# Attention stage: new placement of look-ahead steps across the four head groups, and RMS statistics of the second layer moved to the scalar engine

A Trainium2 kernel in raw Bass, reviewed for correctness before it was run.

## The reference

~~~python
import numpy as np
import jax
import jax.numpy as jnp
def _softmax(x, axis=-1):
    return jax.nn.softmax(x, axis=axis)
def _gelu(x):
    return jax.nn.gelu(x, approximate=True)
def _silu(x):
    return jax.nn.silu(x)
def _sigmoid(x):
    return jax.nn.sigmoid(x)
def _layernorm(x, axis=-1, eps=1e-05):
    m = jnp.mean(x, axis=axis, keepdims=True)
    v = jnp.var(x, axis=axis, keepdims=True)
    return (x - m) / jnp.sqrt(v + eps)
def _scatter_add(tgt, idx, src, axis=0):
    return tgt.at[idx].add(src)
def _segment_sum(src, seg, n):
    return jax.ops.segment_sum(src, seg, n)
kernel_name = 'mk_cond_seq_d2_seqx_r2_f11f21'
def setup_inputs(seed: int=0):
    np.random.seed(seed)
    _w = jnp.asarray
    def _rec_inputs():
        import jax
        import jax.numpy as jnp
        _rk = jax.random.key(seed)
        x = -0.0002928 + 1 * jax.random.normal(jax.random.fold_in(_rk, 1), (8, 512, 512), jnp.float32)
        _lenS = 512 - jax.random.randint(jax.random.fold_in(_rk, 7), (8,), 0, max(1, 512 // 4) + 1, jnp.int32)
        _lenS2 = 512 - jax.random.randint(jax.random.fold_in(_rk, 8), (8,), 0, max(1, 512 // 4) + 1, jnp.int32)
        cond_1024 = 0.000887014 + 1.03683 * jax.random.normal(jax.random.fold_in(_rk, 11), (8, 512), jnp.float32)
        fside_BxSx3_0 = jax.random.uniform(jax.random.fold_in(_rk, 12), (8, 512, 3), jnp.float32, 0.0, 0.999943)
        return (x, cond_1024, fside_BxSx3_0)
    x, cond_1024, fside_BxSx3_0 = _rec_inputs()
    def _L0_cond_setup():
        import jax, jax.numpy as jnp
        import numpy as np
        DIM = 512
        HEADS = 16
        HIDDEN = 2048
        EPS = 1e-05
        def _ln(h):
            mu = jnp.mean(h, axis=-1, keepdims=True)
            var = jnp.var(h, axis=-1, keepdims=True)
            return (h - mu) / jnp.sqrt(var + EPS)
        key = jax.random.key(seed)
        ks = jax.random.split(key, 11)
        B, N, D, H = (2, 1024, DIM, HIDDEN)
        s = lambda fan: 1.0 / np.sqrt(fan)
        return {'x': jax.random.normal(ks[0], (B, N, D), jnp.float32), 'c': jax.random.normal(ks[1], (B, D), jnp.float32), 'w_qkv': jax.random.normal(ks[2], (D, 3 * D), jnp.float32) * s(D), 'w_proj': jax.random.normal(ks[3], (D, D), jnp.float32) * s(D), 'b_proj': jax.random.normal(ks[4], (D,), jnp.float32) * 0.01, 'w_fc1': jax.random.normal(ks[5], (D, H), jnp.float32) * s(D), 'b_fc1': jax.random.normal(ks[6], (H,), jnp.float32) * 0.01, 'w_fc2': jax.random.normal(ks[7], (H, D), jnp.float32) * s(H), 'b_fc2': jax.random.normal(ks[8], (D,), jnp.float32) * 0.01, 'w_ada': jax.random.normal(ks[9], (D, 6 * D), jnp.float32) * s(D), 'b_ada': jax.random.normal(ks[10], (6 * D,), jnp.float32) * 0.01}
    _L0_cond_all = _L0_cond_setup()
    _L0_cond_in = {k: v for k, v in _L0_cond_all.items() if k in ('w_qkv', 'w_proj', 'b_proj', 'w_fc1', 'b_fc1', 'w_fc2', 'b_fc2', 'w_ada', 'b_ada')}
    del _L0_cond_all
    def _L1_cond_setup():
        import jax, jax.numpy as jnp
        import numpy as np
        HID = 512
        HEADS = 16
        HEAD_DIM = HID // HEADS
        ROPE_DIM = HEAD_DIM // 6 * 6
        HALF = ROPE_DIM // 3 // 2
        SWIGLU_HID = int(2 * (HID * 4) / 3)
        EPS = 1e-06
        THETA = 10000.0
        def rmsnorm(x, w, eps=EPS):
            xf = x.astype(jnp.float32)
            v = jnp.mean(xf * xf, axis=-1, keepdims=True)
            return w * (xf * jax.lax.rsqrt(v + eps)).astype(x.dtype)
        def modulate(x, shift, scale):
            return x * (1.0 + scale) + shift
        def rope_freqs():
            return 1.0 / THETA ** (jnp.arange(HALF, dtype=jnp.float32) / HALF)
        def apply_rope3d(q, k, positions):
            freqs = rope_freqs()
            ang = positions[..., :, None] * freqs
            ang = ang.reshape(ang.shape[0], ang.shape[1], -1)
            cos = jnp.cos(ang)[:, :, None, :]
            sin = jnp.sin(ang)[:, :, None, :]
            def rot(t):
                B, N, H, D = t.shape
                tr = t.reshape(B, N, H, D // 2, 2)
                t0, t1 = (tr[..., 0], tr[..., 1])
                out = jnp.stack([t0 * cos - t1 * sin, t0 * sin + t1 * cos], axis=-1)
                return out.reshape(B, N, H, D)
            return (rot(q), rot(k))
        key = jax.random.key(seed)
        ks = jax.random.split(key, 12)
        B, N = (2, 1024)
        s = 0.02
        return {'x': jax.random.normal(ks[0], (B, N, HID), jnp.float32), 'c': jax.random.normal(ks[1], (B, HID), jnp.float32), 'positions': jax.random.uniform(ks[2], (B, N, 3), jnp.float32), 'norm1_w': jnp.ones((HID,), jnp.float32), 'qkv_w': jax.random.normal(ks[3], (3 * HID, HID), jnp.float32) * s, 'q_norm_w': jnp.ones((HEAD_DIM,), jnp.float32), 'k_norm_w': jnp.ones((HEAD_DIM,), jnp.float32), 'proj_w': jax.random.normal(ks[4], (HID, HID), jnp.float32) * s, 'proj_b': jnp.zeros((HID,), jnp.float32), 'norm2_w': jnp.ones((HID,), jnp.float32), 'w1': jax.random.normal(ks[5], (SWIGLU_HID, HID), jnp.float32) * s, 'w3': jax.random.normal(ks[6], (SWIGLU_HID, HID), jnp.float32) * s, 'w2': jax.random.normal(ks[7], (HID, SWIGLU_HID), jnp.float32) * s, 'ada_w': jax.random.normal(ks[8], (6 * HID, HID), jnp.float32) * s, 'ada_b': jnp.zeros((6 * HID,), jnp.float32)}
    _L1_cond_all = _L1_cond_setup()
    _L1_cond_in = {k: v for k, v in _L1_cond_all.items() if k in ('norm1_w', 'qkv_w', 'q_norm_w', 'k_norm_w', 'proj_w', 'proj_b', 'norm2_w', 'w1', 'w3', 'w2', 'ada_w', 'ada_b')}
    del _L1_cond_all
    return {'x': x, 'cond_1024': cond_1024, 'fside_BxSx3_0': fside_BxSx3_0, 'L0_cond_w_qkv': _L0_cond_in['w_qkv'], 'L0_cond_w_proj': _L0_cond_in['w_proj'], 'L0_cond_b_proj': _L0_cond_in['b_proj'], 'L0_cond_w_fc1': _L0_cond_in['w_fc1'], 'L0_cond_b_fc1': _L0_cond_in['b_fc1'], 'L0_cond_w_fc2': _L0_cond_in['w_fc2'], 'L0_cond_b_fc2': _L0_cond_in['b_fc2'], 'L0_cond_w_ada': _L0_cond_in['w_ada'], 'L0_cond_b_ada': _L0_cond_in['b_ada'], 'L1_cond_norm1_w': _L1_cond_in['norm1_w'], 'L1_cond_qkv_w': _L1_cond_in['qkv_w'], 'L1_cond_q_norm_w': _L1_cond_in['q_norm_w'], 'L1_cond_k_norm_w': _L1_cond_in['k_norm_w'], 'L1_cond_proj_w': _L1_cond_in['proj_w'], 'L1_cond_proj_b': _L1_cond_in['proj_b'], 'L1_cond_norm2_w': _L1_cond_in['norm2_w'], 'L1_cond_w1': _L1_cond_in['w1'], 'L1_cond_w3': _L1_cond_in['w3'], 'L1_cond_w2': _L1_cond_in['w2'], 'L1_cond_ada_w': _L1_cond_in['ada_w'], 'L1_cond_ada_b': _L1_cond_in['ada_b']}
def reference(x, cond_1024, fside_BxSx3_0, L0_cond_w_qkv, L0_cond_w_proj, L0_cond_b_proj, L0_cond_w_fc1, L0_cond_b_fc1, L0_cond_w_fc2, L0_cond_b_fc2, L0_cond_w_ada, L0_cond_b_ada, L1_cond_norm1_w, L1_cond_qkv_w, L1_cond_q_norm_w, L1_cond_k_norm_w, L1_cond_proj_w, L1_cond_proj_b, L1_cond_norm2_w, L1_cond_w1, L1_cond_w3, L1_cond_w2, L1_cond_ada_w, L1_cond_ada_b):
    import jax
    import jax.numpy as jnp
    def _L0_cond_ref(x, c, w_qkv, w_proj, b_proj, w_fc1, b_fc1, w_fc2, b_fc2, w_ada, b_ada):
        import jax, jax.numpy as jnp
        import numpy as np
        DIM = 512
        HEADS = 16
        HIDDEN = 2048
        EPS = 1e-05
        def _ln(h):
            mu = jnp.mean(h, axis=-1, keepdims=True)
            var = jnp.var(h, axis=-1, keepdims=True)
            return (h - mu) / jnp.sqrt(var + EPS)
        B, N, D = x.shape
        hd = D // HEADS
        scale = hd ** (-0.5)
        mod = jax.nn.silu(c) @ w_ada + b_ada
        shift_msa, scale_msa, gate_msa, shift_mlp, scale_mlp, gate_mlp = jnp.split(mod, 6, axis=1)
        h = _ln(x) * (1.0 + scale_msa[:, None, :]) + shift_msa[:, None, :]
        qkv = (h @ w_qkv).reshape(B, N, 3, HEADS, hd)
        q = qkv[:, :, 0].transpose(0, 2, 1, 3)
        k = qkv[:, :, 1].transpose(0, 2, 1, 3)
        v = qkv[:, :, 2].transpose(0, 2, 1, 3)
        attn = jax.nn.softmax(jnp.einsum('bhqd,bhkd->bhqk', q, k) * scale, axis=-1)
        o = jnp.einsum('bhqk,bhkd->bhqd', attn, v).transpose(0, 2, 1, 3).reshape(B, N, D)
        o = o @ w_proj + b_proj
        x = x + gate_msa[:, None, :] * o
        h2 = _ln(x) * (1.0 + scale_mlp[:, None, :]) + shift_mlp[:, None, :]
        m = jax.nn.gelu(h2 @ w_fc1 + b_fc1, approximate=False) @ w_fc2 + b_fc2
        return x + gate_mlp[:, None, :] * m
    def _L1_cond_ref(x, c, positions, norm1_w, qkv_w, q_norm_w, k_norm_w, proj_w, proj_b, norm2_w, w1, w3, w2, ada_w, ada_b):
        import jax, jax.numpy as jnp
        import numpy as np
        HID = 512
        HEADS = 16
        HEAD_DIM = HID // HEADS
        ROPE_DIM = HEAD_DIM // 6 * 6
        HALF = ROPE_DIM // 3 // 2
        SWIGLU_HID = int(2 * (HID * 4) / 3)
        EPS = 1e-06
        THETA = 10000.0
        def rmsnorm(x, w, eps=EPS):
            xf = x.astype(jnp.float32)
            v = jnp.mean(xf * xf, axis=-1, keepdims=True)
            return w * (xf * jax.lax.rsqrt(v + eps)).astype(x.dtype)
        def modulate(x, shift, scale):
            return x * (1.0 + scale) + shift
        def rope_freqs():
            return 1.0 / THETA ** (jnp.arange(HALF, dtype=jnp.float32) / HALF)
        def apply_rope3d(q, k, positions):
            freqs = rope_freqs()
            ang = positions[..., :, None] * freqs
            ang = ang.reshape(ang.shape[0], ang.shape[1], -1)
            cos = jnp.cos(ang)[:, :, None, :]
            sin = jnp.sin(ang)[:, :, None, :]
            def rot(t):
                B, N, H, D = t.shape
                tr = t.reshape(B, N, H, D // 2, 2)
                t0, t1 = (tr[..., 0], tr[..., 1])
                out = jnp.stack([t0 * cos - t1 * sin, t0 * sin + t1 * cos], axis=-1)
                return out.reshape(B, N, H, D)
            return (rot(q), rot(k))
        B, N, C = x.shape
        H, D = (HEADS, HEAD_DIM)
        mod = (c @ ada_w.T + ada_b)[:, None, :]
        sh_msa, sc_msa, g_msa, sh_mlp, sc_mlp, g_mlp = jnp.split(mod, 6, axis=-1)
        h = modulate(rmsnorm(x, norm1_w), sh_msa, sc_msa)
        qkv = (h @ qkv_w.T).reshape(B, N, 3, H, D)
        q, k, v = (qkv[:, :, 0], qkv[:, :, 1], qkv[:, :, 2])
        q = rmsnorm(q, q_norm_w)
        k = rmsnorm(k, k_norm_w)
        q_r, k_r = apply_rope3d(q[..., :ROPE_DIM], k[..., :ROPE_DIM], positions)
        q = jnp.concatenate([q_r, q[..., ROPE_DIM:]], axis=-1)
        k = jnp.concatenate([k_r, k[..., ROPE_DIM:]], axis=-1)
        scale = D ** (-0.5)
        attn = jnp.einsum('bnhd,bmhd->bhnm', q, k) * scale
        attn = jax.nn.softmax(attn, axis=-1)
        o = jnp.einsum('bhnm,bmhd->bnhd', attn, v).reshape(B, N, C)
        o = o @ proj_w.T + proj_b
        x = x + g_msa * o
        h2 = modulate(rmsnorm(x, norm2_w), sh_mlp, sc_mlp)
        ff = jax.nn.silu(h2 @ w1.T) * (h2 @ w3.T) @ w2.T
        x = x + g_mlp * ff
        return x
    x = _L0_cond_ref(x, cond_1024, L0_cond_w_qkv, L0_cond_w_proj, L0_cond_b_proj, L0_cond_w_fc1, L0_cond_b_fc1, L0_cond_w_fc2, L0_cond_b_fc2, L0_cond_w_ada, L0_cond_b_ada)
    x = _L1_cond_ref(x, cond_1024, fside_BxSx3_0, L1_cond_norm1_w, L1_cond_qkv_w, L1_cond_q_norm_w, L1_cond_k_norm_w, L1_cond_proj_w, L1_cond_proj_b, L1_cond_norm2_w, L1_cond_w1, L1_cond_w3, L1_cond_w2, L1_cond_ada_w, L1_cond_ada_b)
    return x
_drawn_inputs = setup_inputs
def setup_inputs(seed=0):
    import zlib
    import numpy as np
    out = dict(_drawn_inputs(seed))
    spreads = {'L1_cond_norm1_w': (1.0, 0.6),
     'L1_cond_q_norm_w': (1.0, 0.6),
     'L1_cond_k_norm_w': (1.0, 0.6),
     'L1_cond_proj_b': (0.0, 0.1),
     'L1_cond_norm2_w': (1.0, 0.6),
     'L1_cond_ada_b': (0.0, 0.388)}
    factors = {'fside_BxSx3_0': 8.0,
     'L0_cond_b_proj': 8.0,
     'L0_cond_b_fc1': 8.0,
     'L0_cond_b_fc2': 8.0,
     'L0_cond_b_ada': 4.454}
    for name, (base, spread) in spreads.items():
        noise = np.random.default_rng([zlib.crc32(name.encode()), seed]).standard_normal(out[name].shape)
        drawn = base * np.exp(spread * noise) if base else spread * noise
        out[name] = jnp.asarray(drawn.astype(out[name].dtype))
    for name, factor in factors.items():
        out[name] = (out[name] * factor).astype(out[name].dtype)
    return out
~~~

## The kernel before

This version passed the check below.

Parts that the change does not touch are left out, as marked.

~~~python
from contextlib import ExitStack
import numpy as np
import concourse.bass as bass
from concourse import mybir
F32 = mybir.dt.float32
F32R = mybir.dt.float32r
ALU = mybir.AluOpType
ACT = mybir.ActivationFunctionType
AX = mybir.AxisListType
ds = bass.ds
P = 128
B, N, D = 8, 512, 512
HEADS = 16
HD = D // HEADS
TT = N // P
DC = D // P
GH = P // HD
NG = HEADS // GH
HID = (2048, 1365)
EPS = (1e-5, 1e-6)
PAIRS = HD // 2
KROWS = 3 * HD
AROWS = KROWS + 2
SCALE = float(HD) ** -0.5
TWO_PI = 6.283185307179586
PI_A, PI_B = 6.28125, 0.0019350051879882812
PI_C = TWO_PI - PI_A - PI_B
ROUND = 12582912.0
class Banks:
    def __init__(self, before, per, now, b):
        count = lambda uses, bank: sum(1 for _, k in uses if k == bank)
        self.opening = b is None
# ... lines 33 to 52 left out
class Stage:
    def __init__(self, nc, ctx, name, banks, sems):
        self.nc = nc
        self.name = name
        self.bank = [ctx.enter_context(nc.psum_tensor(f"{name}_bank{i}", [P, 512], F32)) for i in range(banks)]
        self.sem = {s: ctx.enter_context(nc.semaphore(f"{name}_{s}")) for s in sems}
    def __getitem__(self, s):
        return self.sem[s]
def over_sequences(eng, body, before=None):
    if before is not None:
        before()
# ... lines 64 to 71 left out
def modulation_stage(nc, dram, mod_rows, modT, ident):
    with ExitStack() as ctx:
        sb = lambda n, s, d=F32: ctx.enter_context(nc.sbuf_tensor(n, s, d))
# ... lines 75 to 132 left out
        def _(dve):
            dve.wait_ge(st["b_in"], 64)
            for l in range(2):
                dve.wait_ge(st["filled"], l + 1)
                for j in range(6):
                    dve.tensor_tensor(rows[:, l, j * D:(j + 1) * D],
                                      st.bank[2 * l + j // 4][32 * (j % 4):32 * (j % 4) + B, :],
                                      bias[:, l, j * D:(j + 1) * D], ALU.add).then_inc(st["rows_ready"], 1)
            dve.wait_ge(st["turned"], 2)
            dve.tensor_copy(modT[:].rearrange("p l k b -> p (l k b)"), st.bank[4][:, 0:2 * 16 * B])
# ... lines 143 to 151 left out
class WeightLoader:
    def __init__(self, nc, ctx, name, slots, pieces):
        self.slots, self.pieces = slots, pieces
        self.sem = {s: ctx.enter_context(nc.semaphore(f"{name}_w_{s}")) for s in
# ... lines 156 to 174 left out
    def ready(self, eng, i):
        eng.wait_ge(self.sem["low_done"], i + 1)
def norm_stats(dve, l, x, stats, mv, t):
    dve.bn_stats(stats[:, t, :], x[:, t, :])
    dve.drain()
    dve.bn_aggr(mv[:, t, :], stats[:, t, :])
def norm_power_input(dve, l, mv, power_in, eps):
    dve.drain()
    if l == 0:
        return dve.tensor_scalar(power_in[:, :], mv[:, :, 1], eps, None, ALU.add)
    dve.tensor_tensor(power_in[:, :], mv[:, :, 0], mv[:, :, 0], ALU.mult)
    dve.drain()
    return dve.scalar_tensor_tensor(out=power_in[:, :], in0=power_in[:, :], scalar=eps, in1=mv[:, :, 1],
                                    op0=ALU.add, op1=ALU.add)
def norm_apply(dve, l, x, mv, rstd, t):
    if l == 0:
        return dve.tensor_scalar(x[:, t, :], x[:, t, :], mv[:, t, 0:1], rstd[:, t:t + 1], ALU.subtract, ALU.mult)
    return dve.tensor_scalar(x[:, t, :], x[:, t, :], rstd[:, t:t + 1], None, ALU.mult)
def attention_opening(l):
    s = [("t", c) for c in range(DC)]
    if l == 1:
        s.append(("tables",))
        for i in range(8):
            s += [("Q", i), ("rope", i)]
        s += [("rope", 8), ("rope", 9)]
    s += [("q", NG), ("k", NG)]
    for t in range(TT):
        s += [("v", t), ("max", NG, t)]
    return s + [("q", NG + 1), ("m", NG), ("k", NG + 1)]
def attention_steps(l, last):
    s = []
    for g in range(NG):
        more = g + 1 < NG or not last
        after = g + 2 < NG or not last
        maxima = lambda a, e: (a, e) if more else (0, 0)
        def ahead(*steps):
            if not last:
                s.extend(steps)
        def query(i):
            ahead(("Q", i), ("rope", i))
        s.append(("s", g, 0, 0, (0, 0)))
        if g > 0:
            s.append(("norm", g - 1, 0))
        s.append(("s", g, 0, 1, (0, 0)))
        if g == 2 - l:
            ahead(("t", 2), ("t", 3))
        if after and (l == 0 or g < 2):
            s.append(("q", g + 2))
        if g > 0:
            s.append(("norm", g - 1, 1))
        if g == 0:
            s.append(("gate_bias",))
        if l == 1 and g == 1:
            ahead(("tables",))
            query(0)
        s.append(("s", g, 1, 0, maxima(0, 3)))
        if g == 0:
            ahead(("stats", 0))
        s.append(("s", g, 1, 1, maxima(3, 6)))
        if g == 0:
            ahead(("stats", 1))
        if l == 1 and g in (1, 2, 3):
            query((1, 4, 7)[g - 1])
        if g > 0:
            s.append(("split_o", g - 1))
        s.append(("s", g, 2, 0, maxima(6, 9)))
        if g == 0:
            ahead(("stats", 2))
        s.append(("s", g, 2, 1, maxima(9, 12)))
        if g == 0:
            ahead(("stats", 3), ("power",))
        if l == 1 and g in (1, 2):
            query((2, 5)[g - 1])
        if l == 1 and g == 3:
            ahead(("rope", 8))
        if g == NG - 1:
            s.append(("residual",))
        s.append(("s", g, 3, 0, maxima(12, 14)))
        if g == 1 - l:
            ahead(("apply", 0), ("apply", 1))
        s.append(("s", g, 3, 1, maxima(14, 16)))
        if g == 1 - l:
            ahead(("apply", 2), ("apply", 3))
        if more:
            s.append(("m", g + 1))
        if after and not (l == 0 or g < 2):
            s.append(("q", g + 2))
        if after:
            s.append(("k", g + 2))
        if g == 1 - l:
            ahead(("t", 0), ("t", 1))
        if l == 1 and g in (1, 2):
            query((3, 6)[g - 1])
        if l == 1 and g == 3:
            ahead(("rope", 9))
        s.append(("values", g))
    s += [("sums", NG - 1), ("norm", NG - 1, 0), ("norm", NG - 1, 1)]
    if not last:
        s += [("v", t) for t in range(TT)]
    return s + [("p", t) for t in range(TT)]
def uses_of(steps):
    return [(s, i % 2) for i, s in enumerate(x for x in steps if x[0] in ("q", "k", "v", "m", "t", "p", "Q"))]
def attention_stage(nc, l, dram, x_in, x_out, mod_rows, modT, ident):
    nm = f"att{l}"
    with ExitStack() as ctx:
        sb = lambda n, s, d=F32: ctx.enter_context(nc.sbuf_tensor(f"{nm}_{n}", s, d))
        w_high, w_low = sb("w_high", [P, DC, 3 * D], F32R), sb("w_low", [P, DC, 3 * D], F32R)
        p_high, p_low = sb("p_high", [P, DC, D], F32R), sb("p_low", [P, DC, D], F32R)
        ones = sb("ones", [P, HD])
        minus_half = sb("minus_half", [P, HEADS])
        keys, queries = sb("keys", [AROWS, 2, GH, N], F32R), sb("queries", [AROWS, 2, GH, N], F32R)
        x = sb("x", [P, TT, D])
        h_full = sb("h_full", [P, N])
        h_high, h_low = sb("h_high", [P, DC, N], F32R), sb("h_low", [P, DC, N], F32R)
        qk_high, qk_low = sb("qk_high", [P, 2, N], F32R), sb("qk_low", [P, 2, N], F32R)
        values = sb("values", [P, TT, D])
        probs = sb("probs", [P, 2, GH, N])
        o_high, o_low = sb("o_high", [P, DC, N], F32R), sb("o_low", [P, DC, N], F32R)
        tmp2 = sb("tmp2", [P, 2, D])
        gate, gate_bias = sb("gate", [P, D]), sb("gate_bias", [P, D])
        row_max = sb("row_max", [P, 2, GH * TT])
        max_high, max_low = sb("max_high", [GH * TT, P], F32R), sb("max_low", [GH * TT, P], F32R)
        stats, mv = sb("stats", [P, TT, 6]), sb("mv", [P, TT, 2])
        power_in, rstd, x_shift = sb("power_in", [P, TT]), sb("rstd", [P, TT]), sb("x_shift", [P, TT])
        if l == 1:
            cos_t, sin_t = sb("cos_t", [P, B * TT, PAIRS]), sb("sin_t", [P, B * TT, PAIRS])
            w_turn = sb("w_turn", [P, 2, PAIRS, 2])
            w_swap = sb("w_swap", [P, 2, PAIRS, 2])
            qk_nat = sb("qk_nat", [P, 2, TT, N])
            turn, swap = sb("turn", [P, TT, 2, PAIRS, 2]), sb("swap", [P, TT, 2, PAIRS, 2])
            squares = h_full
            turned, swapped = sb("turned", [P, N]), sb("swapped", [P, N])
            ssum, sinv = sb("ssum", [P, 2, HEADS]), sb("sinv", [P, 2, HEADS])
            room = values[:].rearrange("p t n -> p (t n)")
            n_ang = B * TT * 15
            angle, turns, part = (room[:, i * n_ang:(i + 1) * n_ang] for i in range(3))
            pos = room[:, 3 * n_ang:3 * n_ang + B * TT * 3].rearrange("p (t a) -> p t a", a=3)
            freqs = room[:, 3 * n_ang + 96:3 * n_ang + 101]
            wrow = room[:, 3 * n_ang + 104:3 * n_ang + 104 + 2 * HD].rearrange("p (s a e) -> p s a e", s=2, e=2)
        st = Stage(nc, ctx, nm, 8, [
            "filled", "free0", "free1", "max_filled", "max_free", "score_filled", "exp_done", "pv_done", "o_read",
            "o_ready", "high_done", "max_high_done", "stacked0", "stacked1", "rows0", "rows1", "x_loaded",
            "power_ready", "rstd_ready", "x_normed", "h_full_done", "h_ready", "res_loaded", "gate_loaded",
            "x_done", "stored", "noted", "consts", "o_inverse", "o_scaled", "o_high_done"]
            + ["nat_done", "sum_ready", "inv_ready", "scaled", "swap_done", "roped", "tables_ready",
               "tab_in", "tab_reduced", "tab_sin", "tab_ready"] * l)
        gen, mxb, scb = st.bank[0:2], st.bank[2:4], st.bank[4:6]
        o_acc, s_acc = st.bank[6], st.bank[7]
        before = uses_of(attention_opening(l))
        per = uses_of(attention_steps(l, False))
        def banks_for(b, last):
            return Banks(before, per, uses_of(attention_steps(l, last)), b)
        wv = dram[f"w_qkv{l}"].rearrange("(c p) n -> p c n", p=P)
        blocks = [(wv[:, :, i * D:(i + 1) * D], w_high[:, :, i * D:(i + 1) * D], w_low[:, :, i * D:(i + 1) * D])
                  for i in range(3)]
        blocks.append((dram[f"w_proj{l}"].rearrange("(c p) n -> p c n", p=P), p_high[:], p_low[:]))
        weights = WeightLoader(nc, ctx, nm, [probs[:, i, :, :].rearrange("p h n -> p (h n)") for i in range(2)], blocks)
        block = ctx.enter_context(nc.Block())
        @block.tensor
        def _(pe):
            def claim(u, key):
                pe.wait_ge(st[f"free{u.bank(key)}"], u.freed_before(key))
                return gen[u.bank(key)]
            def split_product(out, terms):
# ... lines 339 to 342 left out
                return mm
            def run(b, steps, u):
                opening = u.opening
                def max_products(g, first, end):
# ... lines 347 to 374 left out
                for step in steps:
# ... lines 376 to 406 left out
                    elif kind in ("q", "k"):
                        gi = step[1] % NG
                        half, a = gi // 2, ("q", "k").index(kind) * 256 + (gi % 2) * P
                        if kind == "q" and gi % 2 == 0:
                            pe.wait_ge(st["roped"], b * 8 + (5 + 8 if gi == 0 else 9))
                        g = claim(u, step)
                        for t in range(TT):
# ... lines 414 to 432 left out
                    elif kind == "s":
                        gi, kt, half, (a, e) = step[1:]
                        if kt == 0 and half == 0:
                            pe.wait_ge(st[f"rows{gi % 2}"], b * 64 + (32 * (gi // 2) + 32))
                        if a == 0 and e > 0:
                            stacked(gi + 1)
                        for i in range(2):
                            score_product(gi, kt, 2 * half + i)
                            max_products(gi + 1, min(a + i, e), min(a + i + 1, e))
                        if kt and half == 0:
                            values_product(gi, kt - 1)
                        elif kt:
                            sums_product(gi, kt - 1)
                        elif gi and half == 0:
                            sums_product(gi - 1, TT - 1)
                        max_products(gi + 1, min(a + 2, e), e)
# ... lines 449 to 467 left out
            pe.wait_ge(st["consts"], 1)
            run(-1, attention_opening(l), Banks(before, per, None, None))
            weights.ready(pe, 3)
            over_sequences(pe, lambda b, last: run(b, attention_steps(l, last), banks_for(b, last)))
        @block.scalar
        def _(act):
            def run(b, steps, u):
                opening = u.opening
                def take_output(gi):
                    if gi == 0:
                        act.wait_ge(st["x_done"], b * TT + 2)
                    else:
                        act.wait_ge(st["o_ready"], b * 8 + 2 * gi)
                    act.wait_ge(st["pv_done"], b * 16 + (4 * gi + 4 + 2))
                    act.activation(tmp2[:, 1, :], o_acc[:], ACT.Copy).then_inc(st["o_read"], 1)
                for step in steps:
                    kind = step[0]
                    if kind in ("t", "Q", "q", "k", "v", "m"):
                        g = gen[u.bank(step)]
                        freed = st[f"free{u.bank(step)}"]
                        act.wait_ge(st["filled"], u.filled(step))
                    if kind == "t":
                        c = step[1]
                        act.wait_ge(st["h_ready"], b * DC + (DC + c + 1))
                        if l == 1 and c == 0:
                            act.wait_ge(st["sum_ready"], b * 8 + 9)
                        act.activation(h_full[:], g[:], ACT.Identity, bias=modT[:, l, c, ds(b + 1, 1)],
                                       scale=modT[:, l, 4 + c, ds(b + 1, 1)]).then_inc(freed, 1)
                        act.drain()
                        act.activation(h_high[:, c, :], h_full[:], ACT.Copy).then_inc(st["h_full_done"], 1)
                    elif kind == "apply":
                        t = step[1]
                        if t == 0:
                            act.wait_ge(st["rstd_ready"], b + 2)
                        if l == 0:
                            ins = act.activation(x[:, t, :], x[:, t, :], ACT.Identity, bias=x_shift[:, t:t + 1],
                                                 scale=rstd[:, t:t + 1])
                        else:
                            ins = act.activation(x[:, t, :], x[:, t, :], ACT.Copy, scale=rstd[:, t:t + 1])
                        ins.then_inc(st["x_normed"], 1)
                    elif kind == "Q":
                        half, t = divmod(step[1], TT)
                        act.activation(qk_nat[:, half, t, :], g[:], ACT.Copy).then_inc(st["nat_done"], 1)
                        act.wait_ge(st["sum_ready"], b * 8 + (8 + step[1] + 1))
                        act.activation(squares[:], g[:], ACT.Square).then_inc(freed, 1)
                    elif kind in ("q", "k"):
                        i = ("q", "k").index(kind)
                        if not opening or step[1] > NG:
                            act.wait_ge(st[f"stacked{(step[1] - 1) % 2}"], b * 192 + (96 * ((step[1] - 1) // 2) + 96))
                        act.activation(qk_high[:, i, :], g[:], ACT.Copy).then_inc(st["high_done"], 1)
# ... lines 518 to 522 left out
                    elif kind == "s":
# ... lines 524 to 526 left out
                        for h in (2 * half, 2 * half + 1):
                            act.wait_ge(st["score_filled"], b * 64 + (16 * gi + 4 * kt + h + 1))
                            act.activation(probs[:, kt % 2, h, :], scb[h % 2][:], ACT.Exp, scale=SCALE
                                           ).then_inc(st["exp_done"], 1)
                        if kt == 0 and half == 1 and gi:
                            take_output(gi - 1)
                    elif kind == "split_o":
                        gi = step[1]
                        act.wait_ge(st["o_scaled"], b * (NG - 1) + (gi + 1))
                        act.activation(o_high[:, gi, :], tmp2[:, 1, :], ACT.Copy).then_inc(st["o_high_done"], 1)
                    elif kind == "sums":
                        take_output(step[1])
            act.sem_inc(st["h_ready"], 1)
            if l == 1:
                act.sem_inc(st["sum_ready"], 1)
                for k, out in enumerate((sin_t, cos_t)):
                    act.wait_ge(st["tab_reduced"], k + 1)
                    act.activation(out[:, :, 0:15], part.rearrange("p (t f) -> p t f", f=15), ACT.Sin
                                   ).then_inc(st["tab_sin"], 1)
            run(-1, [("apply", t) for t in range(TT)], Banks(before, per, None, None))
            weights.high(act, 0)
            steps = attention_opening(l)
            u = Banks(before, per, None, None)
            run(-1, steps[0:DC], u)
            for i in range(1, len(blocks)):
                weights.high(act, i)
            run(-1, steps[DC:], u)
            weights.ready(act, len(blocks) - 1)
            over_sequences(act, lambda b, last: run(b, attention_steps(l, last), banks_for(b, last)))
        @block.vector
        def _(dve):
            def run(b, steps, u):
                def maxima(g, first, end):
                    for n in range(first, end):
                        i, qt = divmod(n, TT)
                        dve.wait_ge(st["max_filled"], b * 64 + (16 * g + n + 1))
                        dve.tensor_reduce(row_max[:, g % 2, n:n + 1], mxb[qt % 2][:], AX.X, ALU.max
                                          ).then_inc(st["max_free"], 1)
                for step in steps:
# ... lines 566 to 569 left out
                    if kind == "t":
                        c = step[1]
                        dve.wait_ge(st["h_full_done"], b * DC + (DC + c + 1))
                        dve.tensor_tensor(h_low[:, c, :], h_full[:], h_high[:, c, :].bitcast(F32), ALU.subtract
                                          ).then_inc(st["h_ready"], 1)
                    elif kind == "rope":
                        i = step[1]
                        if i < 8:
                            key = ("Q", i)
                            dve.wait_ge(st[f"free{u.bank(key)}"], u.released(key))
                            dve.tensor_reduce(ssum[:, i % 2, :], squares[:].rearrange("p (h d) -> p h d", d=HD),
                                              AX.X, ALU.add)
                            dve.drain()
                            dve.tensor_scalar(ssum[:, i % 2, :], ssum[:, i % 2, :], 1.0 / HD, EPS[1], ALU.mult, ALU.add
                                              ).then_inc(st["sum_ready"], 1)
                        if i >= 2:
                            half, t = divmod(i - 2, TT)
                            dve.wait_ge(st["swap_done"], b * 8 + (8 + i - 1))
                            apart = lambda v: v.rearrange("p (r h d) -> p r h d", r=4, d=HD)
                            dve.tensor_tensor(qk_nat[:, half, t, :].rearrange("p (r d h) -> p r h d", r=4, d=HD),
                                              apart(turned[:]), apart(swapped[:]), ALU.add).then_inc(st["roped"], 1)
                            dve.drain()
                        if 1 <= i < 9:
                            half, t = divmod(i - 1, TT)
                            nat = qk_nat[:, half, t, :]
                            dve.wait_ge(st["inv_ready"], b * 8 + (8 + i))
                            dve.tensor_tensor(nat.rearrange("p (h d) -> p h d", d=HD), nat.rearrange("p (h d) -> p h d", d=HD),
                                              sinv[:, (i - 1) % 2, :].unsqueeze(2).to_broadcast([P, HEADS, HD]), ALU.mult
                                              ).then_inc(st["scaled"], 1)
                            dve.drain()
                            dve.tensor_tensor(turned[:].rearrange("p (s h d) -> p s h d", s=2, d=HD),
                                              nat.rearrange("p (s h d) -> p s h d", s=2, d=HD),
                                              turn[:, t, :, :, :].rearrange("p s a e -> p s (a e)").unsqueeze(2)
                                              .to_broadcast([P, 2, HEADS // 2, HD]), ALU.mult)
                            dve.drain()
                    elif kind in ("q", "k"):
# ... lines 606 to 609 left out
                    elif kind == "m":
                        gi = step[1]
                        dve.wait_ge(st["max_high_done"], b * NG + (gi + 1))
                        dve.scalar_tensor_tensor(out=max_low[:], in0=g[0:GH * TT, 0:P], scalar=-1.0,
                                                 in1=max_high[:].bitcast(F32), op0=ALU.mult,
                                                 op1=ALU.subtract).then_inc(freed, 1)
                    elif kind == "max":
                        maxima(step[1], TT * step[2], TT * step[2] + TT)
                    elif kind == "s":
                        maxima(step[1] + 1, *step[4])
                    elif kind == "norm":
                        gi, a = step[1], step[2] * (N // 2)
                        cols = slice(a, a + N // 2)
                        if gi == 0:
                            dve.wait_ge(st["x_done"], b * TT + 2)
                        else:
                            dve.wait_ge(st["o_ready"], b * 8 + 2 * gi)
                        dve.wait_ge(st["pv_done"], b * 16 + (4 * gi + 4 + 2))
                        dve.reciprocal(tmp2[:, 0, cols], s_acc[:, cols]).then_inc(st["o_inverse"], 1)
                        if gi < NG - 1:
                            continue
                        dve.drain()
                        dve.wait_ge(st["o_read"], b * NG + (gi + 2))
                        dve.tensor_tensor(tmp2[:, 1, cols], tmp2[:, 1, cols], tmp2[:, 0, cols], ALU.mult)
                        dve.drain()
                        dve.tensor_copy(o_high[:, gi, cols], tmp2[:, 1, cols])
                        dve.drain()
                        dve.tensor_tensor(o_low[:, gi, cols], tmp2[:, 1, cols], o_high[:, gi, cols].bitcast(F32),
                                          ALU.subtract).then_inc(st["o_ready"], 1)
                    elif kind == "stats":
                        if step[1] == 0:
                            dve.wait_ge(st["x_loaded"], b * 16 + 32)
                        norm_stats(dve, l, x, stats, mv, step[1])
                    elif kind == "power":
                        if l == 0:
                            dve.drain()
                            dve.tensor_scalar(x_shift[:], mv[:, :, 0], -1.0, None, ALU.mult)
                        norm_power_input(dve, l, mv, power_in, EPS[l]).then_inc(st["power_ready"], 1)
                    elif kind == "p":
                        t = step[1]
                        if t == 0:
                            dve.drain()
                            dve.wait_ge(st["gate_loaded"], b * 32 + 32)
                        dve.wait_ge(st["filled"], u.filled(step))
                        dve.wait_ge(st["x_done"], b * TT + (t + 1))
                        dve.tensor_tensor(tmp2[:, t % 2, :], g[:], gate[:], ALU.mult).then_inc(freed, 1)
            dve.sem_inc(st["x_done"], 2)
            if l == 1:
                dve.sem_inc(st["roped"], 1)
                dve.wait_ge(st["tab_in"], 64)
                dve.tensor_copy(w_turn[:], wrow)
                dve.tensor_copy(w_swap[:, :, :, 1], wrow[:, :, :, 0])
                dve.tensor_scalar(w_swap[:, :, :, 0], wrow[:, :, :, 1], -1.0, None, ALU.mult)
                dve.memset(cos_t[:, :, 15:16], 1.0)
                dve.memset(sin_t[:, :, 15:16], 0.0)
                dve.tensor_tensor(angle.rearrange("p (t a f) -> p t a f", a=3, f=5),
                                  pos.unsqueeze(3).to_broadcast([P, B * TT, 3, 5]),
                                  freqs.unsqueeze(1).unsqueeze(1).to_broadcast([P, B * TT, 3, 5]), ALU.mult)
                for k, shift in enumerate((0.0, 0.25)):
                    dve.drain()
                    if k == 1:
                        dve.wait_ge(st["tab_sin"], 1)
                    dve.tensor_scalar(turns, angle, 1.0 / TWO_PI, shift, ALU.mult, ALU.add)
                    dve.drain()
                    dve.tensor_scalar(turns, turns, ROUND, None, ALU.add)
                    dve.drain()
                    dve.tensor_scalar(turns, turns, -ROUND, None, ALU.add)
                    dve.drain()
                    dve.scalar_tensor_tensor(out=part, in0=turns, scalar=-PI_A, in1=angle, op0=ALU.mult, op1=ALU.add)
                    for piece in (PI_B, PI_C):
                        dve.drain()
                        dve.scalar_tensor_tensor(out=part, in0=turns, scalar=-piece, in1=part,
                                                 op0=ALU.mult, op1=ALU.add)
                    dve.drain()
                    dve.tensor_scalar(part, part, TWO_PI * shift, 3.1415925, ALU.add, ALU.min)
                    dve.drain()
                    dve.tensor_scalar(part, part, -3.1415925, None, ALU.max).then_inc(st["tab_reduced"], 1)
                dve.drain().then_inc(st["tab_ready"], 1)
            run(-1, [("stats", t) for t in range(TT)] + [("power",)], None)
            weights.low(dve, 0)
            steps = attention_opening(l)
            u = Banks(before, per, None, None)
            run(-1, steps[0:DC], u)
            for i in range(1, len(blocks)):
                weights.low(dve, i)
            run(-1, steps[DC:], u)
            over_sequences(dve, lambda b, last: run(b, attention_steps(l, last), banks_for(b, last)))
        @block.gpsimd
        def _(pool):
            def run(b, steps, u):
                for step in steps:
                    kind = step[0]
                    if kind == "tables":
                        wait_and_note(pool, st["roped"], b * 8 + (8 + 1), st["noted"])
                        for table, w, trig in ((turn, w_turn, cos_t), (swap, w_swap, sin_t)):
                            for s in range(2):
                                for e in range(2):
                                    pool.tensor_tensor(table[:, :, s, :, e], trig[:, ds(b * TT + TT, TT), :],
                                                       w[:, s, :, e].unsqueeze(1).to_broadcast([P, TT, PAIRS]),
                                                       ALU.mult).then_inc(st["tables_ready"], 1)
                        wait_and_note(pool, st["tables_ready"], b * 8 + 16, st["noted"])
                    elif kind == "rope":
                        i = step[1]
                        if i < 8:
                            wait_and_note(pool, st["sum_ready"], b * 8 + (8 + i + 2), st["noted"])
                            pool.tensor_tensor(sinv[:, i % 2, :], ssum[:, i % 2, :], minus_half[:], ALU.pow
                                               ).then_inc(st["inv_ready"], 1)
                        if 1 <= i < 9:
                            half, t = divmod(i - 1, TT)
                            nat = qk_nat[:, half, t, :].rearrange("p (s h a e) -> p s h a e", s=2, e=2, a=PAIRS)
                            out = swapped[:].rearrange("p (s h a e) -> p s h a e", s=2, e=2, a=PAIRS)
                            wait_and_note(pool, st["scaled"], b * 8 + (8 + i), st["noted"])
                            for s in range(2):
                                for e in range(2):
                                    mult = pool.tensor_tensor(
                                        out[:, s, :, :, e], nat[:, s, :, :, 1 - e],
                                        swap[:, t, s, :, e].unsqueeze(1).to_broadcast([P, HEADS // 2, PAIRS]),
                                        ALU.mult)
                            mult.then_inc(st["swap_done"], 1)
                    elif kind == "power":
                        wait_and_note(pool, st["power_ready"], b + 2, st["noted"])
                        root = pool.tensor_tensor(rstd[:], power_in[:], minus_half[:, 0:TT], ALU.pow)
                        if l == 0:
# ... lines 733 to 776 left out
        def _(sp):
            def run(b, steps, u):
                for step in steps:
                    kind = step[0]
# ... lines 781 to 807 left out
            def body(b, last):
                wait_and_note(sp, st["stored"], b * 64 + 16, st["noted"])
                if not last:
                    sp.dma_start(x[:], seq_view(x_in, b + 1)).then_inc(st["x_loaded"], 16)
                else:
                    sp.dma_start(x[:], seq_view(x_in, b)).then_inc(st["res_loaded"], 16)
# ... lines 814 to 818 left out
            sp.sem_inc(st["stored"], 16)
            sp.dma_start(x[:], seq_view(x_in, 0)).then_inc(st["x_loaded"], 16)
            weights.load(sp)
            run(-1, attention_opening(l), Banks(before, per, None, None))
# ... lines 823 to 849 left out
def mlp_stage(nc, l, dram, x_in, x_out, mod_rows, modT, ident):
# ... lines 851 to 854 left out
    with ExitStack() as ctx:
        sb = lambda n, s, d=F32: ctx.enter_context(nc.sbuf_tensor(f"{nm}_{n}", s, d))
# ... lines 857 to 1015 left out
        def _(dve):
# ... lines 1017 to 1030 left out
            def first():
                dve.wait_ge(st["x_loaded"], 16)
                for t in range(TT):
                    norm_stats(dve, l, x, stats, mv, t)
                norm_power_input(dve, l, mv, power_in, EPS[l]).then_inc(st["power_ready"], 1)
                dve.wait_ge(st["rstd_ready"], 1)
                for t in range(TT):
                    norm_apply(dve, l, x, mv, rstd, t).then_inc(st["x_normed"], 1)
                low_h(0)
                for i in range(len(pieces)):
                    weights.low(dve, i)
            def body(b, last):
                u = banks_for(b, last)
                for step in mlp_steps(l, last):
# ... lines 1045 to 1058 left out
                    elif kind == "stats":
                        if step[1] == 0:
                            dve.wait_ge(st["x_loaded"], b * 16 + 32)
                        norm_stats(dve, l, x, stats, mv, step[1])
                    elif kind == "power":
                        norm_power_input(dve, l, mv, power_in, EPS[l]).then_inc(st["power_ready"], 1)
                    elif kind == "apply":
                        if step[1] == 0:
                            dve.wait_ge(st["rstd_ready"], b + 2)
                        norm_apply(dve, l, x, mv, rstd, step[1]).then_inc(st["x_normed"], 1)
                    elif kind == "split":
                        low_h(b + 1)
# ... lines 1071 to 1083 left out
        def _(pool):
            def power(n):
                wait_and_note(pool, st["power_ready"], n + 1, st["noted"])
                pool.tensor_tensor(rstd[:], power_in[:], minus_half[:], ALU.pow).then_inc(st["rstd_ready"], 1)
            def body(b, last):
                for step in mlp_steps(l, last):
# ... lines 1090 to 1113 left out
        def _(sp):
            def first():
                sp.sem_inc(st["stored"], 16)
                sp.dma_start(x[:], seq_view(x_in, 0)).then_inc(st["x_loaded"], 16)
                weights.load(sp)
                if l == 0:
                    sp.dma_start(hid_bias[:], dram["b_fc1"]).then_inc(st["bias_loaded"], 16)
                sp.wait_ge(st["filled"], DC)
            def body(b, last):
                wait_and_note(sp, st["stored"], b * 64 + 16, st["noted"])
                if not last:
                    sp.dma_start(x[:], seq_view(x_in, b + 1)).then_inc(st["x_loaded"], 16)
                else:
                    sp.dma_start(x[:], seq_view(x_in, b)).then_inc(st["res_loaded"], 16)
# ... lines 1128 to 1143 left out
def build_program(nc, dram, out):
    mod_rows = nc.dram_tensor("mod_rows", [2, B, 6 * D], F32).ap()
    mid = [nc.dram_tensor(f"x_mid{i}", [B, N, D], F32).ap() for i in range(3)]
    with ExitStack() as ctx:
        ident = ctx.enter_context(nc.sbuf_tensor("ident", [P, P], F32))
        modT = ctx.enter_context(nc.sbuf_tensor("modT", [P, 2, 4 * DC, B], F32))
# ... lines 1150 to 1154 left out
def kernel(**inputs):
# ... lines 1156 to 1165 left out
    arrays = {
# ... lines 1167 to 1179 left out
        "freqs": np.tile((1.0 / np.float32(10000.0) ** (np.arange(5, dtype=np.float32) / np.float32(5)))
# ... lines 1181 to 1184 left out
    dram = {k: nc.dram_tensor(f"in_{k}", v.shape, mybir.dt.from_np(v.dtype), kind="ExternalInput").ap()
            for k, v in arrays.items()}
    out = nc.dram_tensor("out_0", (B, N, D), F32, kind="ExternalOutput").ap()
# ... lines 1188 to 1191 left out
~~~

## The change

The change spreads the next sequence's preparation (statistics, normalisation, transposes, Q products, rope steps) and the row-maximum work more evenly over the score steps, so that the tensor engine waits less. In layer 1 the vector engine no longer runs `bn_stats`. The scalar engine squares each token tile with an accumulator output into `square_sum`, and the vector engine turns that into `power_in` with one `tensor_scalar`. All four layer-1 transposes now sit at the end of group 0, the eight Q steps fill groups 1 and 2, and the last rope step moves behind the final normalisation.

~~~diff
--- before.py
+++ after.py
@@ -212,64 +212,69 @@
                 s.extend(steps)
         def query(i):
             ahead(("Q", i), ("rope", i))
         s.append(("s", g, 0, 0, (0, 0)))
+        if g == 2 and l == 0:
+            ahead(("t", 2))
         if g > 0:
             s.append(("norm", g - 1, 0))
         s.append(("s", g, 0, 1, (0, 0)))
-        if g == 2 - l:
-            ahead(("t", 2), ("t", 3))
-        if after and (l == 0 or g < 2):
-            s.append(("q", g + 2))
+        if g == 2 and l == 0:
+            ahead(("t", 3))
         if g > 0:
             s.append(("norm", g - 1, 1))
         if g == 0:
             s.append(("gate_bias",))
-        if l == 1 and g == 1:
+        if g == 1 and l == 1:
             ahead(("tables",))
-            query(0)
-        s.append(("s", g, 1, 0, maxima(0, 3)))
-        if g == 0:
-            ahead(("stats", 0))
-        s.append(("s", g, 1, 1, maxima(3, 6)))
-        if g == 0:
-            ahead(("stats", 1))
-        if l == 1 and g in (1, 2, 3):
-            query((1, 4, 7)[g - 1])
+        s.append(("s", g, 1, 0, maxima(0, 2)))
+        if after and (l == 0 or g < 2):
+            s.append(("q", g + 2))
+        if l == 1 and g in (1, 2):
+            query(4 * g - 4)
+        s.append(("s", g, 1, 1, maxima(2, 5)))
         if g > 0:
             s.append(("split_o", g - 1))
-        s.append(("s", g, 2, 0, maxima(6, 9)))
-        if g == 0:
+        if l == 1 and g == 0:
+            ahead(("stats", 0), ("stats", 1))
+        s.append(("s", g, 2, 0, maxima(5, 8)))
+        if l == 1 and g in (1, 2):
+            query(4 * g - 3)
+        if l == 1 and g == 0:
             ahead(("stats", 2))
-        s.append(("s", g, 2, 1, maxima(9, 12)))
-        if g == 0:
+        s.append(("s", g, 2, 1, maxima(8, 11)))
+        if l == 1 and g == 0:
             ahead(("stats", 3), ("power",))
-        if l == 1 and g in (1, 2):
-            query((2, 5)[g - 1])
-        if l == 1 and g == 3:
-            ahead(("rope", 8))
         if g == NG - 1:
             s.append(("residual",))
-        s.append(("s", g, 3, 0, maxima(12, 14)))
+        if l == 0 and g == 1:
+            ahead(("apply", 0), ("apply", 1))
+        s.append(("s", g, 3, 0, maxima(11, 14)))
+        if l == 1 and g in (1, 2):
+            query(4 * g - 2)
         if g == 1 - l:
-            ahead(("apply", 0), ("apply", 1))
+            ahead(*[("apply", t) for t in ((2, 3) if l == 0 else range(TT))])
         s.append(("s", g, 3, 1, maxima(14, 16)))
-        if g == 1 - l:
-            ahead(("apply", 2), ("apply", 3))
         if more:
             s.append(("m", g + 1))
+        if l == 0 and g == 0:
+            ahead(("stats", 0), ("stats", 1), ("stats", 2))
         if after and not (l == 0 or g < 2):
             s.append(("q", g + 2))
         if after:
             s.append(("k", g + 2))
+        if l == 0 and g == 0:
+            ahead(("stats", 3), ("power",))
         if g == 1 - l:
-            ahead(("t", 0), ("t", 1))
+            ahead(*[("t", c) for c in ((0, 1) if l == 0 else range(DC))])
         if l == 1 and g in (1, 2):
-            query((3, 6)[g - 1])
+            query(4 * g - 1)
         if l == 1 and g == 3:
-            ahead(("rope", 9))
+            ahead(("rope", 8))
         s.append(("values", g))
     s += [("sums", NG - 1), ("norm", NG - 1, 0), ("norm", NG - 1, 1)]
+    if l == 1 and not last:
+        s.append(("rope", 9))
     if not last:
         s += [("v", t) for t in range(TT)]
     return s + [("p", t) for t in range(TT)]
 def uses_of(steps):
@@ -301,8 +306,9 @@
             w_turn = sb("w_turn", [P, 2, PAIRS, 2])
             w_swap = sb("w_swap", [P, 2, PAIRS, 2])
             qk_nat = sb("qk_nat", [P, 2, TT, N])
             turn, swap = sb("turn", [P, TT, 2, PAIRS, 2]), sb("swap", [P, TT, 2, PAIRS, 2])
+            square_sum = sb("square_sum", [P, TT])
             squares = h_full
             turned, swapped = sb("turned", [P, N]), sb("swapped", [P, N])
             ssum, sinv = sb("ssum", [P, 2, HEADS]), sb("sinv", [P, 2, HEADS])
             room = values[:].rearrange("p t n -> p (t n)")
@@ -315,9 +321,9 @@
             "filled", "free0", "free1", "max_filled", "max_free", "score_filled", "exp_done", "pv_done", "o_read",
             "o_ready", "high_done", "max_high_done", "stacked0", "stacked1", "rows0", "rows1", "x_loaded",
             "power_ready", "rstd_ready", "x_normed", "h_full_done", "h_ready", "res_loaded", "gate_loaded",
             "x_done", "stored", "noted", "consts", "o_inverse", "o_scaled", "o_high_done"]
-            + ["nat_done", "sum_ready", "inv_ready", "scaled", "swap_done", "roped", "tables_ready",
+            + ["nat_done", "sum_ready", "inv_ready", "scaled", "swap_done", "roped", "tables_ready", "squared",
                "tab_in", "tab_reduced", "tab_sin", "tab_ready"] * l)
         gen, mxb, scb = st.bank[0:2], st.bank[2:4], st.bank[4:6]
         o_acc, s_acc = st.bank[6], st.bank[7]
         before = uses_of(attention_opening(l))
@@ -494,8 +500,15 @@
                         act.activation(h_full[:], g[:], ACT.Identity, bias=modT[:, l, c, ds(b + 1, 1)],
                                        scale=modT[:, l, 4 + c, ds(b + 1, 1)]).then_inc(freed, 1)
                         act.drain()
                         act.activation(h_high[:, c, :], h_full[:], ACT.Copy).then_inc(st["h_full_done"], 1)
+                    elif kind == "stats" and l == 1:
+                        t = step[1]
+                        if t == 0:
+                            act.wait_ge(st["x_loaded"], b * 16 + 32)
+                            act.wait_ge(st["sum_ready"], b * 8 + 9)
+                        act.activation(squares[:], x[:, t, :], ACT.Square, accum_out=square_sum[:, t:t + 1]
+                                       ).then_inc(st["squared"], 1)
                     elif kind == "apply":
                         t = step[1]
                         if t == 0:
                             act.wait_ge(st["rstd_ready"], b + 2)
@@ -542,9 +555,9 @@
                 for k, out in enumerate((sin_t, cos_t)):
                     act.wait_ge(st["tab_reduced"], k + 1)
                     act.activation(out[:, :, 0:15], part.rearrange("p (t f) -> p t f", f=15), ACT.Sin
                                    ).then_inc(st["tab_sin"], 1)
-            run(-1, [("apply", t) for t in range(TT)], Banks(before, per, None, None))
+            run(-1, [("stats", t) for t in range(TT)] + [("apply", t) for t in range(TT)], Banks(before, per, None, None))
             weights.high(act, 0)
             steps = attention_opening(l)
             u = Banks(before, per, None, None)
             run(-1, steps[0:DC], u)
@@ -635,17 +648,21 @@
                         dve.tensor_copy(o_high[:, gi, cols], tmp2[:, 1, cols])
                         dve.drain()
                         dve.tensor_tensor(o_low[:, gi, cols], tmp2[:, 1, cols], o_high[:, gi, cols].bitcast(F32),
                                           ALU.subtract).then_inc(st["o_ready"], 1)
-                    elif kind == "stats":
+                    elif kind == "stats" and l == 0:
                         if step[1] == 0:
                             dve.wait_ge(st["x_loaded"], b * 16 + 32)
                         norm_stats(dve, l, x, stats, mv, step[1])
                     elif kind == "power":
                         if l == 0:
                             dve.drain()
                             dve.tensor_scalar(x_shift[:], mv[:, :, 0], -1.0, None, ALU.mult)
-                        norm_power_input(dve, l, mv, power_in, EPS[l]).then_inc(st["power_ready"], 1)
+                            norm_power_input(dve, l, mv, power_in, EPS[l]).then_inc(st["power_ready"], 1)
+                        else:
+                            dve.wait_ge(st["squared"], b * TT + 2 * TT)
+                            dve.tensor_scalar(power_in[:, :], square_sum[:, :], 1.0 / D, EPS[1], ALU.mult, ALU.add
+                                              ).then_inc(st["power_ready"], 1)
                     elif kind == "p":
                         t = step[1]
                         if t == 0:
                             dve.drain()
~~~

## The check

The check is the build for the chip, then a run in the instruction-level simulator with its race detector on. The run must end, and the outputs must be finite and agree with the reference within bounds. The ways it can end:

A. it passes
B. a data race: two accesses to the same memory (SBUF, PSUM or DRAM) that nothing orders, a PSUM bank conflict among them
C. a semaphore race: a wait that different increments can meet, or an increment or clear that is not ordered with a wait and can change what the wait sees
D. deadlock or hang: instructions wait on each other for ever, whether the build finds the cycle, the simulator stops, or the run times out
E. NaN or inf turns up in an output or on the way
F. wrong values: finite, but they differ from the reference by more than the check allows
G. a read of memory that was never written or still holds another tile's data, or an access out of bounds
H. the build refuses the kernel: no space, an operand or instruction that the hardware rules do not allow, or a check of the builder such as low-precision accumulation
I. the chip stops the program with an error

## The review, before the run

**`squares` (alias of `h_full`), layer 1.** This place deserves the least trust.
- ACT now writes it in four `stats` steps, in `t` and in `Q`.
- Before `stats 0`, ACT waits `sum_ready >= b*8 + 9`. The count is 1 initially plus 8 per sequence, so it is 8b+9 once the last `rope` reduction of the previous round has read the buffer. In the opening (b = -1) the wait is 1, met by ACT's own `sem_inc`.
- `t 0` comes after `apply 0`, which waited `rstd_ready`, and that follows `squared`. `Q 0` needs `h_low` of `t 3` through PE and `filled`.
- `stats 0` and `stats 1` overwrite `squares` back to back on ACT with no drain. Nobody reads those values. Both writes come from one in-order engine.
- Existing code already relies on in-order completion: only the last of four Pool writes to `swapped` increments `swap_done`. A detector that also demands a drain for write-after-write would object here.

**`square_sum` and `squared`.** ACT adds 4 per sequence. DVE waits `b*TT + 2*TT`: 4 in the opening, 8 at b = 0, which matches. The next overwrite follows ACT's `rstd_ready` wait, which lies downstream of DVE's read through `power_ready` and Pool.

**`x`.** ACT waits `x_loaded >= b*16 + 32`, the same count DVE used. The in-place `apply` is ordered behind `stats` by squared, power and rstd.

**`h_high`/`h_low`.**
- In layer 1, `q`/`k` are gated by `roped` and work on `qk_nat`, so all four `t` steps may run in group 0. The last readers of the old `h` are the `v` steps, whose `filled` ACT has already awaited.
- In layer 0, `k(3)` still precedes `t 0`, and `t 3` still precedes `q(4)`.

**`qk_nat`.** `Q 0..3` overwrite half 0, last read by `q/k(4)` and `q/k(5)` of the preceding round. `Q 4..7` overwrite half 1 in group 2, after `k(3)` at the end of group 1.

**`roped` counts.** `q(4)` waits 8b+13, four ropes of the new sequence. `rope 5` delivers the fourth in group 2, before `q(4)`. `q(2)` of the next round needs all eight, and `rope 9` now supplies the last before `v`. `tables` waits the same total. On the final trip `rope 8` and `rope 9` are both suppressed.

**Maxima.** The slices 0–2, 2–5, 5–8, 8–11, 11–14 and 14–16 cover 16 exactly once. PE and DVE take them from the same tuple. `a == 0` with `e > 0` still triggers `stacked`.

**Deadlock.**
- DVE at `power` waits for `stats 3`, which ACT reaches after the exponentials of `s(0,2,1)`. PE can supply those, because DVE finishes maxima 8–10 before `power`. ACT's `apply 0` comes one step later.
- In layer 0, `t 2` before `norm(1,0)` needs only `t 1`'s `h_ready`. PE's next use of the `s_acc` bank comes later, in `s(2,1,1)`.
- In layer 1, Pool runs `rope 0` before `split_o(0)`, DVE's `rope 1` needs `Q 1` and that `inv_ready`, and ACT runs `split_o(0)` before `Q 1`.

**PSUM banks.** Uses per sequence stay at 24 for layer 0 and 32 for layer 1, both even. Bank numbers and `released`/`filled` counts are derived from the new list on every engine.

**Space.** Layer 1 comes to about 212,720 bytes per partition, including `ident` and `modT`. The Trainium skill's "SBUF — State Buffer" page gives roughly 208 KiB usable, 212,992 bytes. Another 16 bytes fit even with modest padding, but the margin is small.

**Numerics.** `sum(x²)/D + eps` equals the former variance plus squared mean, in fp32. Layer 0 keeps its `bn_stats` path, with `norm_power_input` now inside the `l == 0` branch. The MLP stage is untouched.

Chances: A 82%, B 8%, C 1%, D 3%, E 1%, F 2%, G 1%, H 2%, I 0%.

Forecast: A

## The result

The version failed with a data race.

~~~text
RaceCondition: Single-core race (core 0)
WRITE(att1_h_full) without proper synchronization with prior op WRITE(att1_h_full) which is Activation instruction #1000, but this WRITE is only synchronized with Activation instructions through #998.
Prior Instruction I-7171 : ACT Activation wait:S[att1_sum_ready]>=1 out=[dt.float32@att1_h_full_set:[[512, 128], [1, 512]], dt.float32@att1_square_sum_set:[[4, 128], [1, 1]]] in=[dt.float32@att1_x_set:[[2048, 128], [1, 512]], 0, 1, 0] func=ActivationFunctionType.Square  update:S[att1_squared]++1
Current Instruction I-7172 : ACT Activation out=[dt.float32@att1_h_full_set:[[512, 128], [1, 512]], dt.float32@att1_square_sum_set+1:[[4, 128], [1, 1]]] in=[dt.float32@att1_x_set+512:[[2048, 128], [1, 512]], 0, 1, 0] func=ActivationFunctionType.Square  update:S[att1_squared]++1
~~~

## The repair

A later version passed the same check. Against the failing version:

~~~diff
--- before.py
+++ after.py
@@ -490,28 +490,30 @@
                     kind = step[0]
                     if kind in ("t", "Q", "q", "k", "v", "m"):
                         g = gen[u.bank(step)]
                         freed = st[f"free{u.bank(step)}"]
                         act.wait_ge(st["filled"], u.filled(step))
                     if kind == "t":
                         c = step[1]
                         act.wait_ge(st["h_ready"], b * DC + (DC + c + 1))
                         if l == 1 and c == 0:
-                            act.wait_ge(st["sum_ready"], b * 8 + 9)
+                            act.drain()
                         act.activation(h_full[:], g[:], ACT.Identity, bias=modT[:, l, c, ds(b + 1, 1)],
                                        scale=modT[:, l, 4 + c, ds(b + 1, 1)]).then_inc(freed, 1)
                         act.drain()
                         act.activation(h_high[:, c, :], h_full[:], ACT.Copy).then_inc(st["h_full_done"], 1)
                     elif kind == "stats" and l == 1:
                         t = step[1]
                         if t == 0:
                             act.wait_ge(st["x_loaded"], b * 16 + 32)
                             act.wait_ge(st["sum_ready"], b * 8 + 9)
+                        else:
+                            act.drain()
                         act.activation(squares[:], x[:, t, :], ACT.Square, accum_out=square_sum[:, t:t + 1]
                                        ).then_inc(st["squared"], 1)
                     elif kind == "apply":
                         t = step[1]
                         if t == 0:
                             act.wait_ge(st["rstd_ready"], b + 2)
                         if l == 0:
                             ins = act.activation(x[:, t, :], x[:, t, :], ACT.Identity, bias=x_shift[:, t:t + 1],
                                                  scale=rstd[:, t:t + 1])
~~~

## Which parts matter

Each of these was run through the same check:

- only the part of the repair at lines 499 to 499 (from `act.wait_ge(st["sum_ready"], b * 8 + 9)`) of the failing version: failed with a data race, as before
- only the part of the repair at lines 509 to 509 (from `act.activation(squares[:], x[:, t, :], ACT.Square, accum_out=square_su`) of the failing version: passed the check

## Why

**The lines.** The new branch on the scalar engine loops over four token tiles with one scratch output:

`act.activation(squares[:], x[:, t, :], ACT.Square, accum_out=square_sum[:, t:t + 1]`

`squares` is `h_full`, one `[P, N]` buffer. Of the outputs, only `square_sum[:, t:t + 1]` moves with `t`, so each step writes all of `h_full` again. The waits stand under `if t == 0:`. Steps 1, 2 and 3 have no wait and no drain in front of the write.

**How the message comes about.** The layer-1 opening runs `[("stats", t) for t in range(TT)] + [("apply", t) for t in range(TT)]` with b = -1.
- The prior instruction, I-7171, waits for `att1_sum_ready` at 1. That is `b * 8 + 9` with b = -1, and it reads `x` at offset 0, so it is `stats 0`. ACT's own `act.sem_inc(st["sum_ready"], 1)` supplies the count.
- The current instruction, I-7172, carries no wait. It reads `x_set+512` and accumulates into `square_sum_set+1`, so it is `stats 1` of the same opening run.
- I-7171 is Activation #1000, while the engine has proof of completion only through #998. The second write to `att1_h_full` is therefore unordered with the first.

For two ACT instructions like these, being later on the same engine does not count as ordering for the detector. I-7171 raises `squared`, but ACT never waits on `squared`; only the vector engine does, at `power`.

**Why the older writes to this buffer passed.**
- Each `t` step waits `h_ready`, which the vector engine raises after reading `h_full`; ACT's own increment serves the very first `t` step.
- Each `Q` step waits `sum_ready`, which follows the reduction that reads `squares`; ACT's own increment serves the very first `Q` step.

After the first `t` or `Q` step of a round, the wait goes through the reader of the previous contents, and so proves that the previous write finished. In layer 1, the extra `sum_ready` wait at `t 0` does the same for the `Q` writes, and `Q 0` follows `t 3`, which drains ACT after its write to `h_full`. The discarded squares of a `stats` step have no reader, so no such wait arises.

**The repair.** The added `else:` with `act.drain()` before `stats 1`, `2` and `3` removes the fault: alone, it passed the check. The drain makes the earlier ACT instruction finish first, so it gives a real order and does more than quiet the detector. `stats 0` needs none: its `sum_ready` wait covers the `Q` writes of the round before.

The other hunk, which replaces the `sum_ready` wait at `t 0` by `act.drain()`, has nothing to do with the fault. Alone, it failed with a data race as before, and the drain in `stats` passed without it. `t 0` is already ordered: `apply 0` waits `rstd_ready`, which follows `power_ready`, which follows all four increments of `squared`.

**Not settled.** The message names one pair. In the loop body, `stats 0` and `stats 1` are again adjacent. Score steps lie between `stats 1`, `stats 2` and `stats 3`, and whether their waits would have ordered those writes depends on lines left out. Giving each `stats` step its own scratch output would also remove the overlap (not run), but three new `[P, N]` buffers add 6,144 bytes per partition, more than the margin counted in the review.

## On a chip

By the code, probably only the checker objects: no one reads the squares left in `h_full` by a `stats` step, each `square_sum` column is separate, and the next writer, `t 0`, comes after `rstd_ready`. The Trainium skill's "ScalarE: Activation LUTs" page says back-to-back ACTIVATEs overlap by about 93 ns, so the two instructions can be in flight together. No chip run is shown, nor anything on how overlapping accumulator outputs behave.

## The review in hindsight

The review found the exact pair and dismissed it: "`stats 0` and `stats 1` overwrite `squares` back to back on ACT with no drain. Nobody reads those values. Both writes come from one in-order engine." It even wrote that a detector demanding a drain "would object here", then gave B 8%.

The step that went wrong was the comparison: "Existing code already relies on in-order completion: only the last of four Pool writes to `swapped` increments `swap_done`." That was not checked against the addresses. Those four writes go to `out[:, s, :, :, e]` with different `s` and `e`, so they never touch the same elements. They show that the check lets one increment on the last instruction vouch for earlier ones to another engine. They say nothing about two same-engine writes to the same bytes.

The passing code held better evidence. In the `t` branch ACT drains between writing `h_full` and reading it, so the same engine was not taken as ordered with itself. Each earlier overwrite of `h_full` on ACT also stood behind `h_ready`, `sum_ready` or the drain of the `t` step before it. Steps 1 to 3 of the new branch were the first shown to overwrite it with none of these in the branch, and "nobody reads those values" is the reason why no wait was there.

## What to carry to other kernels

When an instruction is kept only for its accumulator output, look at the main output it discards: repeated writes to one scratch buffer that no wait or drain orders are write-after-write races to this detector, even on one engine and with no reader. A buffer with readers often gets its ordering through them, so for a new use without a reader, check what orders it, and add a drain or wait where nothing does. Before citing existing code as a precedent for a missing drain, check that its writes overlap in address.
